# A change to a kernel

A Trainium2 kernel in raw Bass for eight cores. Each change is traced through the code before it is run; then its result is given, and at the end why.

## The inputs

From the reference program:

~~~python
kernel_name = 'mk_adaln_d1_jaxref_1024_f83685'
def setup_inputs(seed: int = 0):
    np.random.seed(seed)
    _w = jnp.asarray
    def _L0_attn_setup():
        import jax, jax.numpy as jnp
        import numpy as np
        B, S, D_IN = (4, 2048, 1024)
        D_Q = D_K = D_V = 1024
        key = jax.random.key(seed)
        ks = jax.random.split(key, 6)
        s = lambda d: 1.0 / np.sqrt(d)
        return {'x': jax.random.normal(ks[0], (B, S, D_IN), dtype=jnp.float32), 'Wk': jax.random.normal(ks[1], (D_K, D_IN), dtype=jnp.float32) * s(D_IN), 'Wq': jax.random.normal(ks[2], (D_Q, D_IN), dtype=jnp.float32) * s(D_IN), 'Wv': jax.random.normal(ks[3], (D_V, D_IN), dtype=jnp.float32) * s(D_IN), 'Wa': jax.random.normal(ks[4], (D_Q, D_K), dtype=jnp.float32) * s(D_K), 'Wb': jax.random.normal(ks[5], (D_V, D_V), dtype=jnp.float32) * s(D_V)}
    _L0_attn_in = _L0_attn_setup()
    def _L0_ffn_setup():
        import jax, jax.numpy as jnp
        import numpy as np
        BITS = 8
        LORA_RANK = 16
        LORA_ALPHA = 32
        SCALING = LORA_ALPHA / LORA_RANK
        def fake_quant_weight(w, bits=BITS):
            qmax = 2.0 ** (bits - 1) - 1
            scale = jnp.max(jnp.abs(w)) / qmax
            wq = jnp.clip(jnp.round(w / scale), -qmax - 1, qmax) * scale
            return w + jax.lax.stop_gradient(wq - w)
        def qat_lora_linear(x, W, b, A, B):
            Wq = fake_quant_weight(W)
            base = jnp.einsum('bsi,oi->bso', x, Wq) + b
            lora = jnp.einsum('bsr,or->bso', jnp.einsum('bsi,ri->bsr', x, A), B)
            return base + SCALING * lora
        key = jax.random.key(seed)
        ks = jax.random.split(key, 9)
        d, f = (1024, 4096)
        s_in = 1.0 / np.sqrt(d)
        s_ff = 1.0 / np.sqrt(f)
        return {'hidden_states': jax.random.normal(ks[0], (4, 2048, d), jnp.float32), 'W_fc': jax.random.normal(ks[1], (f, d), jnp.float32) * s_in, 'b_fc': jnp.zeros((f,), jnp.float32), 'A_fc': jax.random.normal(ks[2], (LORA_RANK, d), jnp.float32) * s_in, 'B_fc': jnp.zeros((f, LORA_RANK), jnp.float32), 'W_proj': jax.random.normal(ks[3], (d, f), jnp.float32) * s_ff, 'b_proj': jnp.zeros((d,), jnp.float32), 'A_proj': jax.random.normal(ks[4], (LORA_RANK, f), jnp.float32) * s_ff, 'B_proj': jnp.zeros((d, LORA_RANK), jnp.float32)}
    _L0_ffn_in = _L0_ffn_setup()
    _L0_c = _w((lambda *s: np.random.randn(*s).astype(np.float32) * 0.05)(4, 1024))
    _L0_wmod = _w((lambda *s: np.random.randn(*s).astype(np.float32) * 0.05)(1024, 6 * 1024) * (1024 ** -0.5))
    _d = {
        "L0_attn_x": _L0_attn_in["x"],
        "L0_attn_Wk": _L0_attn_in["Wk"],
        "L0_attn_Wq": _L0_attn_in["Wq"],
        "L0_attn_Wv": _L0_attn_in["Wv"],
        "L0_attn_Wa": _L0_attn_in["Wa"],
        "L0_attn_Wb": _L0_attn_in["Wb"],
        "L0_ffn_W_fc": _L0_ffn_in["W_fc"],
        "L0_ffn_b_fc": _L0_ffn_in["b_fc"],
        "L0_ffn_A_fc": _L0_ffn_in["A_fc"],
        "L0_ffn_B_fc": _L0_ffn_in["B_fc"],
        "L0_ffn_W_proj": _L0_ffn_in["W_proj"],
        "L0_ffn_b_proj": _L0_ffn_in["b_proj"],
        "L0_ffn_A_proj": _L0_ffn_in["A_proj"],
        "L0_ffn_B_proj": _L0_ffn_in["B_proj"],
        "L0_c": _L0_c,
        "L0_wmod": _L0_wmod,
    }
    _x0 = _d["L0_attn_x"]
    _d["L0_attn_x"] = jax.random.normal(jax.random.fold_in(jax.random.key(seed), 1), (4, 4096, 1024), dtype=_x0.dtype)
    del _x0
    return _d
~~~

## The kernel

This version passes the check below. Parts that the changes do not touch are left out, as marked.

~~~python
import numpy as np
import ml_dtypes
import concourse.bass as bass
import concourse.mybir as mybir
from concourse.bass_utils import run_bass_kernel_spmd
from concourse.alu_op_type import AluOpType as OP
from contextlib import ExitStack
F32 = mybir.dt.float32
BF16 = mybir.dt.bfloat16
AF = mybir.ActivationFunctionType
AX = mybir.AxisListType
S, OWN, D, FF, R = 4096, 2048, 1024, 4096, 16
NCH = 8
NQT = 16
NKT = 32
MAGIC = 12582912.0
SEG = ("sa", "ca", "ga", "sb", "cb", "gb")
SEG_COL = {"sa": 0, "ca": 1, "ga": 2, "sb": 3, "cb": 4, "gb": 5}
MACS = [8, 0, 8, 8, 8] + [0] * 11
AMAX_A = [0, 0, 3, 3, 3, 4, 4, 4, 4] + [0] * 7
AMAX_B = [0, 0, 2, 2, 2, 9, 8, 8, 8] + [0] * 7
QUANT_A = [0] * 10 + [5, 5, 5, 5, 5, 5]
QUANT_B = [0] * 9 + [6, 5, 5, 5, 5, 5, 3]
I_FIN = 9
N_EARLY = 6
NQO = 6
LOADS = []
FREED = []
SLOT = []
RING0 = (0, 1, 2, 3, 10, 11, 12, 13, 4, 5, 6, 7)
RING1 = (4, 5, 6, 7, 0, 1, 2, 3)
def _stage(kind, k, sem, count, slot):
    LOADS.append((kind, k))
    FREED.append((sem, count))
    SLOT.append(slot)
def _wm(k, slot):
    _stage("wm", k, "mac", k + 1, slot)
def _x(k, slot):
    _stage("x", k, "xnp" if k % 2 else "xn", k // 2 + 1, slot)
for _c in range(8):
    _stage("wa", _c, "wa", _c + 1, RING0[len(LOADS) % 12])
    _stage("wq", _c, "wq", _c + 1, RING0[len(LOADS) % 12])
for _c in range(8):
    _stage("wk", _c, "wk", _c + 1, RING0[len(LOADS) % 12])
for _k in range(4):
    _x(_k, RING0[len(LOADS) % 12])
for _k in range(16):
    _wm(_k, RING0[len(LOADS) % 12])
    if _k % 4 == 3:
        _x(4 + _k // 4, RING0[len(LOADS) % 12])
for _k in range(8, 32):
    _x(_k, RING1[len(LOADS) % 8])
N_X = len(LOADS)
for _k in range(8):
    _wm(16 + _k, len(LOADS) % 4)
for _c in range(8):
    _stage("wb", _c, "wb", _c + 1, len(LOADS) % 4)
for _c in range(8):
    _stage("wv", _c, "wv", _c + 1, len(LOADS) % 4)
N_START = len(LOADS)
RING = (0, 1, 2, 3, 8, 9)
_n = {"wm": 24, "am": 0, "qz": 0}
def _fill(kind, count):
    for _ in range(count):
        k = _n[kind]
        sem = {"wm": "mac", "am": "amx", "qz": "qz2"}[kind]
        _stage(kind, k, sem, k + 1, RING[(len(LOADS) - N_START) % 6])
        _n[kind] = k + 1
N_IT = []
for _i in range(NQT):
    _fill("am", AMAX_A[_i])
    _fill("qz", QUANT_A[_i])
    if _i >= 2:
        _fill("wm", MACS[_i])
    _fill("am", AMAX_B[_i])
    _fill("qz", QUANT_B[_i])
    if _i == NQT - 1:
        for _k in range(4):
            _stage("lo", _k, "lora", _k + 1, (8, 9, 2, 3)[_k])
    N_IT.append(len(LOADS))
PLACE = {what: n for n, what in enumerate(LOADS)}
BEFORE, USES = [], []
for _m in range(len(LOADS)):
    _same = [j for j in range(_m) if SLOT[j] == SLOT[_m]]
    BEFORE.append(_same[-1] if _same else None)
    USES.append(len(_same) + 1)
SEMS = (
    "ld0", "kset", "silu", "st0", "st1", "st2", "st3", "st4", "st5", "st6", "st7", "st8", "st9", "st10", "st11", "st12", "st13",
    "wa", "wq", "wk", "wv", "wb", "mac", "mpe", "mev", "gbst",
    "t2mm", "t2a", "mmm", "ma", "vmm", "vev",
    "bns", "lnv", "lstd", "rstd", "nmean", "xn", "xnp", "xtr", "kfe", "hown", "qmm", "qev",
    "qb0", "qb1", "qb2", "qb3", "ql0", "ql1",
    "sA", "sB", "mA", "nm", "expA", "expB", "corr", "resc", "linv",
    "trA", "trB", "tAe", "tBe", "pv", "ahv", "aht", "ahe", "op", "x1v", "ln2",
    "xr", "x1s0", "x1s1", "x1s2", "x1s3",
    "gmx", "amx", "amr", "amst", "amg", "fin", "lora", "qz1", "qz2",
    "qf0", "qf1", "qf2", "qf3", "qf4", "qf5", "qp0", "qp1", "qp2", "qp3", "qp4", "qp5",
    "std2", "rs2", "wf0", "wf1", "wf2", "wf3", "wf4", "wf5", "wf6", "wf7",
    "wp0", "wp1", "wp2", "wp3", "gbl", "gbs", "fx0", "fx1", "fxn", "ftr", "fh2",
    "l1mm", "l1e", "fc", "gelu", "l2mm", "l2e", "pj", "pjm", "rl0", "rl1", "radd",
    "outv", "outd0", "outd1",
)
def build():
    nc = bass.Bass("TRN2", target_bir_lowering=False, dynamic_dma_scratch_size=4096)
    def dram(name, shape, dt, kind):
        return nc.dram_tensor(name, shape, dt, kind=kind).ap()
    def din(name, shape, dt=F32):
        return dram(name, shape, dt, "ExternalInput")
    x_in = din("x_in", [S, D])
    ccol_in = din("ccol_in", [128, 8])
    wmod_in = din("wmod_in", [D, 6 * D])
    wk_in = din("wk_in", [D, D])
    wq_in = din("wq_in", [D, D])
    wv_in = din("wv_in", [8, 128, 1024])
    wa_in = din("wa_in", [D, D])
    wbT_in = din("wbT_in", [D, D])
    wfcT_in = din("wfcT_in", [D, FF])
    wpjT_in = din("wpjT_in", [FF, D])
    bfc_in = din("bfc_in", [128, 32])
    bpj_in = din("bpj_in", [1, D])
    lora_in = din("lora_in", [4, 128, 1024])
    idb_in = din("idb_in", [128, 128], BF16)
    out_hbm = dram("out", [OWN, D], F32, "ExternalOutput")
    x1_hbm = dram("x1_sc", [OWN, D], F32, "Internal")
    q_hbm = dram("q_sc", [NQT, 128, NCH, 128], BF16, "Internal")
    wfq_hbm = dram("wfq_sc", [D, FF], BF16, "Internal")
    wpq_hbm = dram("wpq_sc", [FF, D], BF16, "Internal")
    gb_hbm = dram("gb_sc", [1, D], F32, "Internal")
    am_hbm = dram("am_sc", [128, 2], F32, "Internal")
    es = ExitStack()
    def sb(name, cols, dt=F32):
        return es.enter_context(nc.sbuf_tensor(name, [128, cols], dt))
    KF = sb("KF", 32768, BF16)
    VT = sb("VT", 32768, BF16)
    R2 = sb("R2", 8192, BF16)
    R1 = sb("R1", 8192, BF16)
    R3 = sb("R3", 8192, BF16)
    ST = sb("ST", 4096)
    XR = sb("XR", 1024)
    MA = sb("MA", 2048)
    BC = sb("BC", 2304)
    QS = sb("QS", 2048, BF16)
    idb = sb("idb", 128, BF16)
    ones = sb("ones", 128)
    epsc = sb("epsc", 1)
    ccol = sb("ccol", 8)
    scol = sb("scol", 8)
    bfc = sb("bfc", 32)
    cols = {n: sb(n + "_col", 8) for n in ("sa", "ca", "sb", "cb")}
    bst = sb("bst", 24)
    mv = sb("mv", 64)
    std1 = sb("std1", 32)
    rstd1 = sb("rstd1", 32)
    nmr1 = sb("nmr1", 32)
    mv2 = sb("mv2", 32)
    std2 = sb("std2", 16)
    rstd2 = sb("rstd2", 16)
    mcol = sb("mcol", 16)
    lcol = sb("lcol", 16)
    amt = sb("amt", 64)
    amr = sb("amr", 2)
    amg = sb("amg", 2)
    inv = sb("inv", 2)
    inv2 = sb("inv2", 2)
    qsc = sb("qsc", 2)
    def stg(n):
        t = SLOT[n]
        if t < 4:
            return ST[:, t * 1024:(t + 1) * 1024]
        if t < 8:
            return R2[:, (t - 4) * 2048:(t - 3) * 2048].bitcast(F32)
        if t < 10:
            return R3[:, (t - 8) * 2048:(t - 7) * 2048].bitcast(F32)
        return VT[:, 8192 + (t - 10) * 2048:8192 + (t - 9) * 2048].bitcast(F32)
    wa_sb, wq_sb = VT[:, 16384:24576], VT[:, 24576:32768]
    wk_sb, t2_sb = KF[:, 16384:24576], KF[:, 24576:32768]
    wb_sb, wv_sb = R3[:], R1[:]
    m_sb, wvb = R1[:], R1[:]
    alphaA, alphaB, alphaT = R2[:, 0:2048], R2[:, 2048:4096], R2[:, 4096:8192]
    acc = [MA[:, 0:1024], MA[:, 1024:2048]]
    ga_bc = BC[:, 0:1024]
    amb = BC[:, 0:256]
    ah = BC[:, 1024:1536].bitcast(BF16)
    ahT = BC[:, 1536:2048].bitcast(BF16)
    qout = [MA[:, 0:512].bitcast(BF16), MA[:, 512:1024].bitcast(BF16)] + [
        R3[:, 4096 + j * 1024:4096 + (j + 1) * 1024] for j in range(4)]
    afc = BC[:, 0:512].bitcast(BF16)
    bfcB = BC[:, 512:1024].bitcast(BF16)
    apj = BC[:, 2048:2304].bitcast(BF16)
    bpjB = MA[:, 1024:1536].bitcast(BF16)
    l1 = MA[:, 1536:1792].bitcast(BF16)
    l2 = MA[:, 1792:2048].bitcast(BF16)
    hid_tiles = [R2, R1]
    gbs_bc, gbb_bc = ST[:, 2048:3072], ST[:, 3072:4096]
    res = [MA[:, 0:1024], XR[:]]
    tmp = BC[:, 1024:1536]
    def hid(oc):
        return hid_tiles[oc // 16][:, (oc % 16) * 512:(oc % 16 + 1) * 512]
    def q_bank(n):
        return n % 4 if n < 24 else 4 + n % 2
    def head_bank(t):
        return BTA if t == 14 else BTB
    def proj_bank(t):
        return 0 if t == 14 else BO
    def ff_bank(kt):
        return 2 + kt % 2 if kt < 4 else BTA + kt % 2
    def tokens_after(n):
        if n < 8:
            return 8 + n // 2 if n % 2 == 1 else None
        return n + 4 if n < 24 else None
    def qring(n):
        t = n % 8
        if t < 4:
            return BC[:, 1024 + t * 256:1024 + (t + 1) * 256].bitcast(BF16)
        return XR[:, (t - 4) * 256:(t - 3) * 256].bitcast(BF16)
    def h2(tb):
        return R3[:, (tb % 2) * 4096:(tb % 2 + 1) * 4096]
    def kf(half, ic, t0, n):
        o = half * 16384 + ic * 2048 + t0
        return KF[:, o:o + n]
    def kf_tile(kt):
        half, t0 = kt // 16, (kt % 16) * 128
        return KF[:, half * 16384:(half + 1) * 16384].rearrange(
            "p (i t) -> p i t", i=8)[:, :, t0:t0 + 128]
    PS = es.enter_context(nc.psum_tensor("PS", [128, 4096], F32))
    def bank(b):
        return PS[:, b * 512:(b + 1) * 512]
    def bankT(b):
        return PS[:, b * 512:(b + 1) * 512].bitcast(BF16)
    pE = PS[:, 0:2048]
    pO = PS[:, 2048:3072]
    BO, BTA, BTB = 4, 6, 7
    COL_BANK = {0: 4, 1: 5, 3: 7, 4: 7}
    sm = {n: es.enter_context(nc.semaphore("s_" + n)) for n in SEMS}
    def st_wait(e, n):
        e.wait_ge(sm["st%d" % SLOT[n]], 16 * USES[n])
    def seg_src(k):
        seg, kc = SEG[k // 8], k % 8
        c0 = SEG_COL[seg] * 1024
        return wmod_in[kc * 128:(kc + 1) * 128, c0:c0 + 1024]
    def w_src(k):
        if k < 32:
            ic, fq = k // 4, k % 4
            return wfcT_in[ic * 128:(ic + 1) * 128, fq * 1024:(fq + 1) * 1024]
        return wpjT_in[(k - 32) * 128:(k - 31) * 128, :]
    def w_dst(k):
        if k < 32:
            ic, fq = k // 4, k % 4
            return wfq_hbm[ic * 128:(ic + 1) * 128, fq * 1024:(fq + 1) * 1024]
        return wpq_hbm[(k - 32) * 128:(k - 31) * 128, :]
    def src_of(kind, k):
        if kind == "wm":
            return seg_src(k)
        if kind == "x":
            return x_in[k * 128:(k + 1) * 128, :]
        if kind in ("am", "qz"):
            return w_src(k)
        if kind == "lo":
            return lora_in[k]
        if kind == "wv":
            return wv_in[k]
        w = {"wa": wa_in, "wq": wq_in, "wk": wk_in, "wb": wbT_in}[kind]
        return w[k * 128:(k + 1) * 128, :]
    def qstore_sem(k):
        return "q%s%d" % ("f" if k < 32 else "p", k % NQO)
    def qstore_count(k):
        return sum(1 for j in range(0 if k < 32 else 32, k + 1) if j % NQO == k % NQO)
    def all_stored(e, ks):
        for j in range(NQO):
            e.wait_ge(sm[qstore_sem(max(k for k in ks if k % NQO == j))],
                      16 * qstore_count(max(k for k in ks if k % NQO == j)))
    with nc.Block() as blk:
        @blk.sync
        def _(e):
            e.dma_start(out=ccol[:], in_=ccol_in).then_inc(sm["ld0"], 16)
            e.dma_start(out=idb[:], in_=idb_in).then_inc(sm["ld0"], 16)
            e.dma_start(out=bfc[:], in_=bfc_in).then_inc(sm["ld0"], 16)
            def load(n):
                if BEFORE[n] is not None:
                    e.wait_ge(sm[FREED[BEFORE[n]][0]], FREED[BEFORE[n]][1])
                if SLOT[n] in (8, 9) and BEFORE[n] is None:
                    e.wait_ge(sm["vmm"], 16)
                e.dma_start(out=stg(n), in_=src_of(*LOADS[n])
                            ).then_inc(sm["st%d" % SLOT[n]], 16)
            n_q = PLACE[("x", 20)]
            for n in range(n_q):
                load(n)
            e.wait_ge(sm["qb0"], 16 * 8)
            for i in range(2):
                e.dma_start(out=QS[:, i * 1024:(i + 1) * 1024], in_=q_hbm[i]
                            ).then_inc(sm["ql%d" % i], 16)
            for n in range(n_q, N_START):
                load(n)
            n = N_START
            for i in range(NQT):
                if i >= 1 and i + 1 < NQT:
                    e.wait_ge(sm["sB"], i)
                    if (i + 1) % 4 == 0:
                        e.wait_ge(sm["qb%d" % ((i + 1) // 4)], 16 * 8)
                    p = (i + 1) % 2
                    e.dma_start(out=QS[:, p * 1024:(p + 1) * 1024], in_=q_hbm[i + 1]
                                ).then_inc(sm["ql%d" % p], 16)
                while n < N_IT[i]:
                    load(n)
                    n += 1
            wf3 = wfq_hbm.rearrange("(i p) f -> p i f", p=128)
            kf3 = KF[:].rearrange("p (i f) -> p i f", i=8)
            def wf_load(j):
                e.dma_start(out=kf3[:, :, j * 512:(j + 1) * 512],
                            in_=wf3[:, :, j * 512:(j + 1) * 512]).then_inc(sm["wf%d" % j], 16)
            def fx_load(kt):
                if kt >= 2:
                    e.wait_ge(sm["fxn"], kt - 1)
                e.dma_start(out=ST[:, (kt % 2) * 1024:(kt % 2 + 1) * 1024],
                            in_=x1_hbm[kt * 128:(kt + 1) * 128, :]
                            ).then_inc(sm["fx%d" % (kt % 2)], 16)
            e.wait_ge(sm["qz2"], 64)
            e.wait_ge(sm["x1s0"], 64)
            fx_load(0)
            fx_load(1)
            all_stored(e, range(32))
            e.wait_ge(sm["sB"], NQT)
            e.wait_ge(sm["hown"], 4)
            wf_load(0)
            wf_load(1)
            e.wait_ge(sm["gbst"], 16)
            e.wait_ge(sm["lora"], 4)
            e.dma_start(out=gbs_bc, in_=gb_hbm.to_broadcast([128, D])
                        ).then_inc(sm["gbl"], 16)
            e.dma_start(out=gbb_bc, in_=bpj_in.to_broadcast([128, D])).then_inc(sm["gbl"], 16)
            wf_load(2)
            fx_load(2)
            wf_load(3)
            fx_load(3)
            for j in range(4, 8):
                wf_load(j)
            all_stored(e, range(32, 64))
            e.wait_ge(sm["pv"], NQT)
            wp3 = wpq_hbm.rearrange("(h p) o -> p h o", p=128)
            vt3 = VT[:].rearrange("p (h o) -> p h o", h=32)
            for j in range(4):
                e.dma_start(out=vt3[:, j * 8:(j + 1) * 8, :], in_=wp3[:, j * 8:(j + 1) * 8, :]
                            ).then_inc(sm["wp%d" % j], 16)
            for tb in range(4):
                for tt in range(4):
                    kt = tb * 4 + tt
                    s = kt % 2
                    if tb < 3:
                        if tt == 0:
                            e.wait_ge(sm["x1s%d" % (tb + 1)], 64)
                        fx_load(kt + 4)
                    if kt >= 2:
                        e.wait_ge(sm["outd%d" % s], 16 * (kt // 2))
                    if kt == 1:
                        e.wait_ge(sm["x1s3"], 64)
                        e.wait_ge(sm["ln2"], 16)
                    e.dma_start(out=res[s], in_=x1_hbm[kt * 128:(kt + 1) * 128, :]
                                ).then_inc(sm["rl%d" % s], 16)
        @blk.gpsimd
        def _(e):
            e.memset(ones[:], 1.0)
            e.memset(epsc[:], 1e-5).then_inc(sm["kset"], 1)
            def cast(kind, c, dst):
                n = PLACE[(kind, c)]
                st_wait(e, n)
                e.tensor_copy(out=dst[:, c * 1024:(c + 1) * 1024], in_=stg(n)
                              ).then_inc(sm[kind], 1)
            for c in range(8):
                cast("wq", c, wq_sb)
            for c in range(8):
                cast("wk", c, wk_sb)
            e.wait_ge(sm["qmm"], 32)
            for c in range(8):
                cast("wb", c, wb_sb)
            for c in range(8):
                cast("wv", c, wv_sb)
            def quant_store(k):
                e.wait_ge(sm["qz2"], k + 1)
                e.dma_start(out=w_dst(k), in_=qout[k % NQO]).then_inc(sm[qstore_sem(k)], 16)
            qk = 0
            for i in range(NQT + 2):
                t = i - 2
                if i == 5:
                    e.wait_ge(sm["mev"], 6)
                    e.dma_start(out=gb_hbm, in_=ga_bc[0:1, :]).then_inc(sm["gbst"], 16)
                if t >= 0:
                    if t == 0:
                        for b in range(4):
                            e.wait_ge(sm["qb%d" % b], 16 * 8)
                    else:
                        e.wait_ge(sm["x1s%d" % ((t - 1) // 4)], 16 * ((t - 1) % 4 + 1))
                        e.wait_ge(sm["ln2"], t)
                    e.dma_start(out=XR[:], in_=x_in[t * 128:(t + 1) * 128, :]
                                ).then_inc(sm["xr"], 16)
                if i == I_FIN:
                    e.wait_ge(sm["amr"], 2)
                    e.dma_start(out=am_hbm, in_=amr[:]).then_inc(sm["amst"], 16)
                    e.wait_ge(sm["amst"], 16)
                    e.wait_ge(sm["gbst"], 16)
                    e.dma_start(out=amb, in_=am_hbm.rearrange("p m -> (p m)")[None, :]
                                .to_broadcast([128, 256])).then_inc(sm["amg"], 16)
                if t >= 0:
                    e.wait_ge(sm["x1v"], 2 * (t + 1))
                    e.dma_start(out=x1_hbm[t * 128:(t + 1) * 128, :], in_=XR[:]
                                ).then_inc(sm["x1s%d" % (t // 4)], 16)
                if i < NQT:
                    for _j in range(QUANT_A[i] + QUANT_B[i]):
                        quant_store(qk)
                        qk += 1
            e.wait_ge(sm["gbs"], 2)
            for kt in range(16):
                s = kt % 2
                e.wait_ge(sm["rl%d" % s], 16 * (kt // 2 + 1))
                e.tensor_tensor(out=res[s], in0=res[s], in1=gbb_bc, op=OP.add
                                ).then_inc(sm["radd"], 1)
                if kt >= 1:
                    e.wait_ge(sm["outv"], 2 * kt)
                    e.dma_start(out=out_hbm[(kt - 1) * 128:kt * 128, :], in_=res[(kt - 1) % 2]
                                ).then_inc(sm["outd%d" % ((kt - 1) % 2)], 16)
            e.wait_ge(sm["outv"], 32)
            e.dma_start(out=out_hbm[15 * 128:16 * 128, :], in_=res[1]
                        ).then_inc(sm["outd1"], 16)
            e.wait_ge(sm["outd0"], 16 * 8)
            e.wait_ge(sm["outd1"], 16 * 8)
            e.engine_nop()
        @blk.vector
        def _(e):
            def mac(k):
                n = PLACE[("wm", k)]
                seg, kc = k // 8, k % 8
                st_wait(e, n)
                if kc == 0:
                    if seg >= 2:
                        e.wait_ge(sm["mpe"], seg - 1)
                    if k == 0:
                        e.wait_ge(sm["silu"], 1)
                    e.tensor_scalar(out=acc[seg % 2], in0=stg(n), scalar1=scol[:, 0:1],
                                    scalar2=None, op0=OP.mult).then_inc(sm["mac"], 1)
                else:
                    e.wait_ge(sm["mac"], k)
                    e.scalar_tensor_tensor(out=acc[seg % 2], in0=stg(n),
                                           scalar=scol[:, kc:kc + 1], in1=acc[seg % 2],
                                           op0=OP.mult, op1=OP.add).then_inc(sm["mac"], 1)
            def col_evict(seg):
                e.wait_ge(sm["mpe"], seg + 1)
                e.tensor_scalar(out=cols[SEG[seg]][:], in0=bank(COL_BANK[seg])[:, 0:8],
                                scalar1=1.0 if SEG[seg] in ("ca", "cb") else 0.0,
                                scalar2=None, op0=OP.add).then_inc(sm["mev"], 1)
            def gate_evict(seg, nself):
                e.wait_ge(sm["mpe"], seg + 1)
                e.tensor_copy(out=ga_bc, in_=pO).then_inc(sm["gmx"], 1)
                e.wait_ge(sm["gmx"], 3 * nself - 2)
                e.scalar_tensor_tensor(out=acc[seg % 2], in0=ga_bc, scalar=-1.0, in1=ga_bc,
                                       op0=OP.mult, op1=OP.max).then_inc(sm["gmx"], 1)
                e.tensor_scalar(out=ga_bc, in0=ga_bc, scalar1=0.0, scalar2=2.0, op0=OP.is_ge,
                                op1=OP.mult)
                e.wait_ge(sm["gmx"], 3 * nself - 1)
                e.tensor_scalar(out=acc[seg % 2], in0=acc[seg % 2], scalar1=0.25, scalar2=None, op0=OP.max
                                ).then_inc(sm["gmx"], 1)
                e.wait_ge(sm["gmx"], 3 * nself)
                e.scalar_tensor_tensor(out=ga_bc, in0=ga_bc, scalar=-1.0, in1=acc[seg % 2],
                                       op0=OP.add, op1=OP.mult).then_inc(sm["mev"], 1)
            def ln_stats(k):
                n = PLACE[("x", k)]
                st_wait(e, n)
                o = (k % 2) * 12
                e.bn_stats(out=bst[:, o:o + 6], in_=stg(n)[:, 0:512])
                e.bn_stats(out=bst[:, o + 6:o + 12], in_=stg(n)[:, 512:1024]
                           ).then_inc(sm["bns"], 1)
                e.wait_ge(sm["bns"], k + 1)
                e.bn_aggr(out=mv[:, 2 * k:2 * k + 2], in_=bst[:, o:o + 12]).then_inc(sm["lnv"], 1)
            def ln_apply(k):
                n = PLACE[("x", k)]
                e.wait_ge(sm["lstd"], k + 1)
                e.reciprocal(out=rstd1[:, k:k + 1], in_=std1[:, k:k + 1]).then_inc(sm["rstd"], 1)
                e.wait_ge(sm["rstd"], k + 1)
                if k % 2 == 1:
                    e.scalar_tensor_tensor(out=nmr1[:, k:k + 1], in0=mv[:, 2 * k:2 * k + 1],
                                           scalar=-1.0, in1=rstd1[:, k:k + 1], op0=OP.mult,
                                           op1=OP.mult).then_inc(sm["nmean"], 1)
                else:
                    if k == 8:
                        e.wait_ge(sm["xnp"], 4)
                    if k == 16:
                        e.wait_ge(sm["t2mm"], 16)
                    e.tensor_scalar(out=VT[:, k * 1024:(k + 1) * 1024], in0=stg(n),
                                    scalar1=mv[:, 2 * k:2 * k + 1], scalar2=rstd1[:, k:k + 1],
                                    op0=OP.subtract, op1=OP.mult).then_inc(sm["xn"], 1)
            def own_block(b):
                e.wait_ge(sm["kfe"], 4 * (b + 1))
                if b == 0:
                    e.wait_ge(sm["mev"], 2)
                if b >= 2:
                    e.wait_ge(sm["qmm"], 8 * (b - 1))
                for ic in range(8):
                    i_ = e.tensor_scalar(out=R3[:, (b % 2) * 4096 + ic * 512:
                                                (b % 2) * 4096 + (ic + 1) * 512],
                                         in0=kf(0, ic, b * 512, 512),
                                         scalar1=cols["ca"][:, ic:ic + 1],
                                         scalar2=cols["sa"][:, ic:ic + 1],
                                         op0=OP.mult, op1=OP.add)
                i_.then_inc(sm["hown"], 1)
            for k in range(4):
                ln_stats(k)
                if k >= 1:
                    ln_apply(k - 1)
            for j in range(16):
                mac(j)
                if j % 4 == 3:
                    k = 4 + j // 4
                    ln_stats(k)
                    ln_apply(k - 1)
                if j == 13:
                    col_evict(0)
            ln_apply(7)
            col_evict(1)
            own_block(0)
            for k in range(8, 32):
                ln_stats(k)
                if k > 8:
                    ln_apply(k - 1)
                if k in (9, 14, 21):
                    own_block({9: 1, 14: 2, 21: 3}[k])
            ln_apply(31)
            def amax(k):
                n = PLACE[("am", k)]
                st_wait(e, n)
                e.tensor_reduce(out=amt[:, k:k + 1], in_=stg(n), axis=AX.X, op=OP.max,
                                apply_absolute_value=True).then_inc(sm["amx"], 1)
            def quant1(k):
                n = PLACE[("qz", k)]
                st_wait(e, n)
                e.tensor_scalar(out=stg(n), in0=stg(n), scalar1=inv[:, k // 32:k // 32 + 1],
                                scalar2=MAGIC, op0=OP.mult, op1=OP.add).then_inc(sm["qz1"], 1)
            def scales():
                e.wait_ge(sm["amx"], 64)
                for m in range(2):
                    e.tensor_reduce(out=amr[:, m:m + 1], in_=amt[:, m * 32:(m + 1) * 32],
                                    axis=AX.X, op=OP.max).then_inc(sm["amr"], 1)
            def scales2():
                e.wait_ge(sm["amg"], 16)
                e.tensor_reduce(out=amg[:], in_=amb.rearrange("p (q m) -> p m q", m=2),
                                axis=AX.X, op=OP.max).then_inc(sm["fin"], 1)
                e.wait_ge(sm["fin"], 1)
                e.reciprocal(out=inv2[:], in_=amg[:]).then_inc(sm["fin"], 1)
                e.tensor_scalar(out=qsc[:], in0=amg[:], scalar1=1.0 / 127.0, scalar2=None,
                                op0=OP.mult).then_inc(sm["fin"], 1)
                e.wait_ge(sm["fin"], 2)
                e.tensor_scalar(out=inv[:], in0=inv2[:], scalar1=127.0, scalar2=None,
                                op0=OP.mult).then_inc(sm["fin"], 1)
                e.tensor_scalar(out=inv2[:], in0=inv2[:], scalar1=254.0, scalar2=None,
                                op0=OP.mult).then_inc(sm["fin"], 1)
                e.wait_ge(sm["fin"], 5)
            def lora_ops():
                e.memset(l1, 0.0)
                e.memset(l2, 0.0)
                for k, (dst, w, sc) in enumerate(((afc, 1024, None), (bfcB, 1024, inv2[:, 0:1]),
                                                  (apj, 512, None), (bpjB, 1024, inv2[:, 1:2]))):
                    n = PLACE[("lo", k)]
                    st_wait(e, n)
                    if sc is None:
                        e.tensor_copy(out=dst, in_=stg(n)[:, 0:w]).then_inc(sm["lora"], 1)
                    else:
                        e.tensor_scalar(out=dst, in0=stg(n)[:, 0:w], scalar1=sc, scalar2=None,
                                        op0=OP.mult).then_inc(sm["lora"], 1)
            def head_scale(t):
                e.wait_ge(sm["aht"], t + 1)
                for ic in range(8):
                    i_ = e.tensor_scalar(out=ahT[:, ic * 128:(ic + 1) * 128],
                                         in0=bankT(head_bank(t))[:, ic * 128:(ic + 1) * 128],
                                         scalar1=cols["ca"][:, ic:ic + 1],
                                         scalar2=cols["sa"][:, ic:ic + 1],
                                         op0=OP.mult, op1=OP.add)
                i_.then_inc(sm["ahe"], 1)
# ... lines 575 to 587 left out
            def sums(t):
                c, m = (t % 2) * 8, (t % 2) * 8
                e.wait_ge(sm["expB"], t + 1)
                e.scalar_tensor_tensor(out=lcol[:, c + 2:c + 3], in0=lcol[:, c:c + 1],
                                       scalar=mcol[:, m + 4:m + 5], in1=lcol[:, c + 1:c + 2],
                                       op0=OP.mult, op1=OP.add).then_inc(sm["linv"], 1)
                e.wait_ge(sm["linv"], 2 * t + 1)
                e.reciprocal(out=lcol[:, c + 3:c + 4], in_=lcol[:, c + 2:c + 3]
                             ).then_inc(sm["linv"], 1)
            def evict_a(i, g):
                b_ = BTB if i == NQT - 1 and g == 1 else BTA
                e.wait_ge(sm["trA"], 2 * i + g + 1)
                e.tensor_copy(out=alphaT[:, g * 1024:(g + 1) * 1024], in_=bankT(b_)
                              ).then_inc(sm["tAe"], 1)
            def ff_norm(kt):
                e.wait_ge(sm["fx%d" % (kt % 2)], 16 * (kt // 2 + 1))
                if kt >= 2:
                    e.wait_ge(sm["ftr"], kt - 1)
                e.tensor_scalar(out=QS[:, (kt % 2) * 1024:(kt % 2 + 1) * 1024],
                                in0=ST[:, (kt % 2) * 1024:(kt % 2 + 1) * 1024],
                                scalar1=mv2[:, 2 * kt:2 * kt + 1], scalar2=rstd2[:, kt:kt + 1],
                                op0=OP.subtract, op1=OP.mult).then_inc(sm["fxn"], 1)
# ... lines 610 to 624 left out
            def ff_l1(tb):
                e.wait_ge(sm["l1mm"], tb + 1)
                e.tensor_copy(out=l1, in_=bank(BTA)).then_inc(sm["l1e"], 1)
            mk, ak, qk = 16, 0, 0
            for i in range(NQT):
                m = (i % 2) * 8
                if i >= 1:
# ... lines 632 to 662 left out
                for _j in range(QUANT_B[i]):
                    quant1(qk)
                    qk += 1
                if i == NQT - 1:
                    lora_ops()
                e.wait_ge(sm["sB"], i + 1)
                e.tensor_reduce(out=mcol[:, m + 2:m + 3], in_=pE, axis=AX.X, op=OP.max,
                                negate=True).then_inc(sm["nm"], 1)
# ... lines 671 to 679 left out
                if i == 1:
                    for g in range(16):
# ... lines 682 to 685 left out
                        e.tensor_tensor(out=wvb[:, o:o + 512],
                                        in0=bank((6, 7, 4, 5)[g % 4]),
                                        in1=ga_bc[:, (g % 2) * 512:(g % 2 + 1) * 512], op=OP.mult
                                        ).then_inc(sm["vev"], 1)
                if i == NQT - 1:
                    e.wait_ge(sm["rs2"], 1)
                    ff_norm(0)
# ... lines 693 to 750 left out
        def _(e):
            e.wait_ge(sm["ld0"], 48)
            e.activation(out=scol[:], in_=ccol[:], func=AF.Silu).then_inc(sm["silu"], 1)
            def cast(kind, c, dst):
                n = PLACE[(kind, c)]
                st_wait(e, n)
                e.activation(out=dst[:, c * 1024:(c + 1) * 1024], in_=stg(n), func=AF.Copy
                             ).then_inc(sm[kind], 1)
            def std_dev(k):
                e.wait_ge(sm["lnv"], k + 1)
                e.activation(out=std1[:, k:k + 1], in_=mv[:, 2 * k + 1:2 * k + 2], func=AF.Sqrt,
                             bias=epsc[:, 0:1]).then_inc(sm["lstd"], 1)
            def keys(k):
                e.wait_ge(sm["xtr"], k + 1)
                if k == 16:
                    e.wait_ge(sm["mmm"], 16)
                e.activation(out=kf_tile(k),
                             in_=bankT(BTA + k % 2).rearrange("p (i t) -> p i t", i=8),
                             func=AF.Copy).then_inc(sm["kfe"], 1)
            def ln_apply(k):
                n = PLACE[("x", k)]
                st_wait(e, n)
                e.wait_ge(sm["nmean"], k // 2 + 1)
                if k == 17:
                    e.wait_ge(sm["t2mm"], 16)
                e.activation(out=VT[:, k * 1024:(k + 1) * 1024], in_=stg(n), func=AF.Identity,
                             scale=rstd1[:, k:k + 1], bias=nmr1[:, k:k + 1]
                             ).then_inc(sm["xnp"], 1)
            def queries(n):
                oc = n % 8
                e.wait_ge(sm["qmm"], n + 1)
                if n >= 8 and n % 8 == 0:
                    e.wait_ge(sm["qb%d" % (n // 8 - 1)], 16 * 8)
                e.activation(out=qring(n), in_=bank(q_bank(n)), func=AF.Copy,
                             scale=cols["ca"][:, oc:oc + 1]).then_inc(sm["qev"], 1)
            def query_store(n):
                b, oc = n // 8, n % 8
                e.wait_ge(sm["qev"], n + 1)
                e.dma_start(out=q_hbm[b * 4:(b + 1) * 4, :, oc, :].rearrange("a p q -> p a q"),
                            in_=qring(n).rearrange("p (a q) -> p a q", a=4)
                            ).then_inc(sm["qb%d" % b], 16)
            def fold1(g):
                e.wait_ge(sm["t2mm"], g + 1)
                e.activation(out=t2_sb[:, g * 512:(g + 1) * 512], in_=bank(g % 8), func=AF.Copy
                             ).then_inc(sm["t2a"], 1)
            def fold2(g):
                e.wait_ge(sm["mmm"], g + 1)
                e.activation(out=m_sb[:, g * 512:(g + 1) * 512], in_=bank(g % 6), func=AF.Copy
                             ).then_inc(sm["ma"], 1)
# ... lines 800 to 827 left out
            def next_tokens(k):
                if k + 3 < 32:
                    std_dev(k + 3)
                if k + 2 < 32 and k % 2 == 1:
                    ln_apply(k + 2)
                keys(k)
# ... lines 834 to 843 left out
            def evict_b(i, g):
                e.wait_ge(sm["trB"], 2 * i + g + 1)
                o = 2048 + g * 1024
                b_ = BTB if i == NQT - 1 and g == 1 else BTA
                e.activation(out=alphaT[:, o:o + 1024], in_=bankT(b_), func=AF.Copy
                             ).then_inc(sm["tBe"], 1)
            def quant2(k):
                e.wait_ge(sm["qz1"], k + 1)
                if k >= NQO:
                    e.wait_ge(sm[qstore_sem(k - NQO)], 16 * qstore_count(k - NQO))
                if k == 0:
                    e.wait_ge(sm["mev"], 6)
                e.activation(out=qout[k % NQO], in_=stg(PLACE[("qz", k)]), func=AF.Copy,
                             bias=-MAGIC).then_inc(sm["qz2"], 1)
            def heads(i):
                c = (i % 2) * 8
                e.wait_ge(sm["pv"], i + 1)
                e.wait_ge(sm["linv"], 2 * i + 2)
                if i >= 1:
                    e.wait_ge(sm["aht"], i)
                e.activation(out=ah, in_=pO, func=AF.Copy, scale=lcol[:, c + 3:c + 4]
                             ).then_inc(sm["ahv"], 1)
            qk = 0
            for i in range(NQT):
                m, c = (i % 2) * 8, (i % 2) * 8
                if i >= 1:
# ... lines 870 to 921 left out
            for tb in range(4):
                for oc in range(32):
                    e.wait_ge(sm["fc"], tb * 32 + oc + 1)
                    if tb == 0 and oc == 0:
                        e.wait_ge(sm["pv"], 16)
                    if tb == 0 and oc == 16:
                        e.wait_ge(sm["op"], 32)
# ... lines 929 to 938 left out
        def _(e):
            def mm(out, lhsT, rhs, k, n):
                return e.matmul(out=out, lhsT=lhsT, rhs=rhs, start=(k == 0), stop=(k == n - 1))
            def t2(g, c):
                kc, h = g // 2, g % 2
                return mm(bank(g % 8), wa_sb[:, c * 1024 + kc * 128:c * 1024 + (kc + 1) * 128],
                          wq_sb[:, c * 1024 + h * 512:c * 1024 + (h + 1) * 512], c, 8)
# ... lines 946 to 957 left out
            def tokens(k):
                e.wait_ge(sm["xnp" if k % 2 else "xn"], k // 2 + 1)
                if k == 0:
                    e.wait_ge(sm["ld0"], 48)
                if k >= 2:
                    e.wait_ge(sm["kfe"], k - 1)
                for ic in range(8):
                    i_ = e.transpose(out=bankT(BTA + k % 2)[:, ic * 128:(ic + 1) * 128],
                                     in_=VT[:, k * 1024 + ic * 128:k * 1024 + (ic + 1) * 128],
                                     identity=idb[:])
                i_.then_inc(sm["xtr"], 1)
# ... lines 969 to 981 left out
            def mod_cols(seg):
                e.wait_ge(sm["mac"], 8 * (seg + 1))
                for ic in range(8):
                    i_ = e.matmul(out=bank(COL_BANK[seg])[:, ic:ic + 1],
                                  lhsT=acc[seg % 2][:, ic * 128:(ic + 1) * 128],
                                  rhs=ones[:, 0:1], start=True, stop=True)
                i_.then_inc(sm["mpe"], 1)
            def mod_gate(seg):
                e.wait_ge(sm["mac"], 8 * (seg + 1))
                for h in range(2):
                    i_ = e.matmul(out=bank(BO + h), lhsT=ones[:],
                                  rhs=acc[seg % 2][:, h * 512:(h + 1) * 512],
                                  start=True, stop=True)
                i_.then_inc(sm["mpe"], 1)
            def vfold(ic):
                for h in range(2):
                    b_ = (6, 7, 4, 5)[(2 * ic + h) % 4]
                    for c in range(8):
                        i_ = mm(bank(b_),
                                wv_sb[:, ic * 1024 + c * 128:ic * 1024 + (c + 1) * 128],
                                wb_sb[:, c * 1024 + h * 512:c * 1024 + (h + 1) * 512], c, 8)
                    i_.then_inc(sm["vmm"], 1)
            def query_mm(n):
                b, oc = n // 8, n % 8
                if oc == 0:
                    e.wait_ge(sm["hown"], b + 1)
                if n >= 4 and n < 24:
                    e.wait_ge(sm["qev"], n - 3)
                elif n >= 26:
                    e.wait_ge(sm["qev"], n - 1)
                for ic in range(8):
                    i_ = mm(bank(q_bank(n)), m_sb[:, ic * 1024 + oc * 128:ic * 1024 + (oc + 1) * 128],
                            R3[:, (b % 2) * 4096 + ic * 512:(b % 2) * 4096 + (ic + 1) * 512],
                            ic, 8)
                i_.then_inc(sm["qmm"], 1)
# ... lines 1017 to 1030 left out
            def scores(i, half, part):
                p = i % 2
                for oc in (2 * part, 2 * part + 1):
                    for jb in range(4):
                        i_ = mm(bank(jb), QS[:, p * 1024 + oc * 128:p * 1024 + (oc + 1) * 128],
                                kf(half, oc, jb * 512, 512), oc, 8)
                if part == 3:
                    i_.then_inc(sm["sB" if half else "sA"], 1)
            def flip(alpha, g, sem, b_=BTA):
                for j in range(8):
                    jb = g * 8 + j
                    i_ = e.transpose(out=bankT(b_)[:, j * 128:(j + 1) * 128],
                                     in_=alpha[:, jb * 128:(jb + 1) * 128], identity=idb[:])
                i_.then_inc(sm[sem], 1)
            def values(i, j0, j1):
                for jc in range(j0, j1):
                    for vc in range(2):
                        i_ = mm(bank(BO + vc), alphaT[:, jc * 128:(jc + 1) * 128],
                                VT[:, jc * 1024 + vc * 512:jc * 1024 + (vc + 1) * 512], jc, 32)
                if j1 == 32:
                    i_.then_inc(sm["pv"], 1)
            def heads_t(t):
                e.wait_ge(sm["ahv"], t + 1)
                for ic in range(8):
                    i_ = e.transpose(out=bankT(head_bank(t))[:, ic * 128:(ic + 1) * 128],
                                     in_=ah[:, ic * 128:(ic + 1) * 128], identity=idb[:])
                i_.then_inc(sm["aht"], 1)
            def out_proj(t):
                e.wait_ge(sm["ahe"], t + 1)
                for vc in range(2):
                    for ic in range(8):
                        i_ = mm(bank(proj_bank(t) + vc), ahT[:, ic * 128:(ic + 1) * 128],
                                wvb[:, ic * 1024 + vc * 512:ic * 1024 + (vc + 1) * 512], ic, 8)
                    i_.then_inc(sm["op"], 1)
            e.wait_ge(sm["qev"], 24)
            e.wait_ge(sm["kfe"], 16)
            for i in range(NQT):
                e.wait_ge(sm["ql%d" % (i % 2)], 16 * (i // 2 + 1))
                if i == 5:
# ... lines 1070 to 1135 left out
                flip(alphaA, 0, "trA")
                if i == NQT - 1:
                    flip(alphaA, 1, "trA", BTB)
                if i >= 2:
                    values(i - 1, 28, 32)
                if i < NQT - 1:
                    e.wait_ge(sm["tAe"], 2 * i + 1)
                    flip(alphaA, 1, "trA")
            def ff_tokens(kt):
                e.wait_ge(sm["fxn"], kt + 1)
                if kt >= 2:
                    e.wait_ge(sm["fh2"], kt - 1)
                for ic in range(8):
                    i_ = e.transpose(out=bankT(ff_bank(kt))[:, ic * 128:(ic + 1) * 128],
                                     in_=QS[:, (kt % 2) * 1024 + ic * 128:
                                            (kt % 2) * 1024 + (ic + 1) * 128], identity=idb[:])
                i_.then_inc(sm["ftr"], 1)
            def ff_l1(tb):
                e.wait_ge(sm["fh2"], 4 * (tb + 1))
                if tb == 0:
                    e.wait_ge(sm["lora"], 4)
                for ic in range(8):
                    i_ = mm(bank(BTA), afc[:, ic * 128:(ic + 1) * 128],
                            h2(tb)[:, ic * 512:(ic + 1) * 512], ic, 8)
                i_.then_inc(sm["l1mm"], 1)
            def ff_group(tb, G):
# ... lines 1162 to 1170 left out
                if tb == 0:
                    e.wait_ge(sm["wf%d" % G], 16)
                for j in range(4):
                    e.matmul(out=bank((G * 4 + j) % 8),
                             lhsT=bfcB[32 * j:32 * (j + 1), G * 128:(G + 1) * 128],
                             rhs=l1[32 * j:32 * (j + 1), :], start=True, stop=False)
                for j in range(4):
# ... lines 1178 to 1182 left out
                    for ic in range(8):
                        o = ic * 4096 + oc * 128
                        i_ = e.matmul(out=bank(oc % 8), lhsT=KF[:, o:o + 128],
                                      rhs=h2(tb)[:, ic * 512:(ic + 1) * 512],
                                      start=False, stop=(ic == 7))
# ... lines 1188 to 1213 left out
            for tb in range(4):
# ... lines 1215 to 1222 left out
                for tt in range(4):
                    kt = tb * 4 + tt
                    for vc in range(2):
                        if kt > 0:
                            e.wait_ge(sm["pjm"], 2 * (kt - 1) + vc + 1)
                        for hc in range(32):
                            if tb == 0 and tt == 0 and vc == 0 and hc % 8 == 0:
                                e.wait_ge(sm["wp%d" % (hc // 8)], 16)
                            o = hc * 1024 + vc * 512
                            e.matmul(out=bank(BO + vc), lhsT=hid(hc)[:, tt * 128:(tt + 1) * 128],
                                     rhs=VT[:, o:o + 512], start=(hc == 0), stop=False)
                        if tt == 0 and vc == 0:
                            e.wait_ge(sm["l2e"], 4 * (tb + 1))
# ... lines 1236 to 1248 left out
_NC_CACHE = {}
def _get_nc():
    if "nc" not in _NC_CACHE:
        _NC_CACHE["nc"] = build()
    return _NC_CACHE["nc"]
# ... lines 1254 to 1256 left out
    def f32(a):
        return np.ascontiguousarray(np.asarray(a, dtype=np.float32))
# ... lines 1259 to 1307 left out
~~~

## The check

Each version is built for the chip and then run in the instruction-level simulator with its race detector on. The run must end, and the outputs must be finite and agree with the reference within bounds. A version can fail by a data race, a semaphore race, a deadlock, NaN or inf, wrong values, a read of memory that it has not written, or a refusal by the build. The simulator fills memory that was never written with NaN and refuses most reads of bytes that still belong to an earlier tile.

## Change 1, to the kernel above

~~~diff
--- before.py
+++ after.py
@@ -7,6 +7,7 @@
 from contextlib import ExitStack
 F32 = mybir.dt.float32
 BF16 = mybir.dt.bfloat16
+I8 = mybir.dt.int8
 AF = mybir.ActivationFunctionType
 AX = mybir.AxisListType
 S, OWN, D, FF, R = 4096, 2048, 1024, 4096, 16
@@ -123,8 +124,8 @@
     out_hbm = dram("out", [OWN, D], F32, "ExternalOutput")
     x1_hbm = dram("x1_sc", [OWN, D], F32, "Internal")
     q_hbm = dram("q_sc", [NQT, 128, NCH, 128], BF16, "Internal")
-    wfq_hbm = dram("wfq_sc", [D, FF], BF16, "Internal")
-    wpq_hbm = dram("wpq_sc", [FF, D], BF16, "Internal")
+    wfq_hbm = dram("wfq_sc", [D, FF], I8, "Internal")
+    wpq_hbm = dram("wpq_sc", [FF, D], I8, "Internal")
     gb_hbm = dram("gb_sc", [1, D], F32, "Internal")
     am_hbm = dram("am_sc", [128, 2], F32, "Internal")
     es = ExitStack()
@@ -182,8 +183,8 @@
     amb = BC[:, 0:256]
     ah = BC[:, 1024:1536].bitcast(BF16)
     ahT = BC[:, 1536:2048].bitcast(BF16)
-    qout = [MA[:, 0:512].bitcast(BF16), MA[:, 512:1024].bitcast(BF16)] + [
-        R3[:, 4096 + j * 1024:4096 + (j + 1) * 1024] for j in range(4)]
+    qout = [MA[:, j * 256:(j + 1) * 256].bitcast(I8) for j in range(4)] + [
+        R3[:, 4096 + j * 512:4096 + (j + 1) * 512].bitcast(I8) for j in range(8)]
     afc = BC[:, 0:512].bitcast(BF16)
     bfcB = BC[:, 512:1024].bitcast(BF16)
     apj = BC[:, 2048:2304].bitcast(BF16)
@@ -303,11 +304,6 @@
                 while n < N_IT[i]:
                     load(n)
                     n += 1
-            wf3 = wfq_hbm.rearrange("(i p) f -> p i f", p=128)
-            kf3 = KF[:].rearrange("p (i f) -> p i f", i=8)
-            def wf_load(j):
-                e.dma_start(out=kf3[:, :, j * 512:(j + 1) * 512],
-                            in_=wf3[:, :, j * 512:(j + 1) * 512]).then_inc(sm["wf%d" % j], 16)
             def fx_load(kt):
                 if kt >= 2:
                     e.wait_ge(sm["fxn"], kt - 1)
@@ -318,29 +314,14 @@
             e.wait_ge(sm["x1s0"], 64)
             fx_load(0)
             fx_load(1)
-            all_stored(e, range(32))
             e.wait_ge(sm["sB"], NQT)
-            e.wait_ge(sm["hown"], 4)
-            wf_load(0)
-            wf_load(1)
             e.wait_ge(sm["gbst"], 16)
             e.wait_ge(sm["lora"], 4)
             e.dma_start(out=gbs_bc, in_=gb_hbm.to_broadcast([128, D])
                         ).then_inc(sm["gbl"], 16)
             e.dma_start(out=gbb_bc, in_=bpj_in.to_broadcast([128, D])).then_inc(sm["gbl"], 16)
-            wf_load(2)
             fx_load(2)
-            wf_load(3)
             fx_load(3)
-            for j in range(4, 8):
-                wf_load(j)
-            all_stored(e, range(32, 64))
-            e.wait_ge(sm["pv"], NQT)
-            wp3 = wpq_hbm.rearrange("(h p) o -> p h o", p=128)
-            vt3 = VT[:].rearrange("p (h o) -> p h o", h=32)
-            for j in range(4):
-                e.dma_start(out=vt3[:, j * 8:(j + 1) * 8, :], in_=wp3[:, j * 8:(j + 1) * 8, :]
-                            ).then_inc(sm["wp%d" % j], 16)
             for tb in range(4):
                 for tt in range(4):
                     kt = tb * 4 + tt
@@ -399,6 +380,24 @@
                     e.wait_ge(sm["gbst"], 16)
                     e.dma_start(out=amb, in_=am_hbm.rearrange("p m -> (p m)")[None, :]
                                 .to_broadcast([128, 256])).then_inc(sm["amg"], 16)
+                if i == NQT:
+                    all_stored(e, range(64))
+                    e.wait_ge(sm["sB"], NQT)
+                    e.wait_ge(sm["hown"], 4)
+                    wf3 = wfq_hbm.rearrange("(i p) f -> p i f", p=128)
+                    kf3 = KF[:].rearrange("p (i f) -> p i f", i=8)
+                    for j in range(8):
+                        e.dma_start(out=kf3[:, :, j * 512:(j + 1) * 512],
+                                    in_=wf3[:, :, j * 512:(j + 1) * 512]
+                                    ).then_inc(sm["wf%d" % j], 16)
+                if i == NQT + 1:
+                    e.wait_ge(sm["pv"], NQT)
+                    wp3 = wpq_hbm.rearrange("(h p) o -> p h o", p=128)
+                    vt3 = VT[:].rearrange("p (h o) -> p h o", h=32)
+                    for j in range(4):
+                        e.dma_start(out=vt3[:, j * 8:(j + 1) * 8, :],
+                                    in_=wp3[:, j * 8:(j + 1) * 8, :]
+                                    ).then_inc(sm["wp%d" % j], 16)
                 if t >= 0:
                     e.wait_ge(sm["x1v"], 2 * (t + 1))
                     e.dma_start(out=x1_hbm[t * 128:(t + 1) * 128, :], in_=XR[:]
~~~

### Trace

1. The diff, in order.
 - `I8 = mybir.dt.int8` is a new dtype name.
 - `wfq_hbm` and `wpq_hbm` become int8 DRAM tensors.
 - `qout` becomes twelve int8 views: four in MA columns 0 to 1023, eight in R3 from column 4096.
 - The sync engine loses `wf_load` and its eight calls, the `wp` loads, and the waits `all_stored(e, range(32))`, `hown` 4, `all_stored(e, range(32, 64))` and `pv` NQT.
 - The gpsimd loop gains, at `i == NQT`, `all_stored(e, range(64))`, `sB`, `hown` and eight `wf` loads; at `i == NQT + 1`, `pv` and four `wp` loads.

2. Sizes of `qout`. `MA[:, j*256:(j+1)*256].bitcast(I8)` is 256 × 4 = 1024 bytes, so 1024 int8 elements, matching the 1024 columns of `w_dst(k)`. An R3 slot is 512 × 2 = 1024 bytes, and the last ends at 4096 + 8·512 = 8192, the end of R3. `NQO` stays 6, so only entries 0 to 5 are used: MA 0:1024 and R3 4096:5120. The old entries covered the same MA range and a larger R3 range, and `quant2` keeps its `mev` 6 wait at k = 0 for MA. No new bytes are touched.

3. Do the values survive int8? `quant1` multiplies by `inv` = 127/absmax and adds MAGIC, leaving a rounded integer; `quant2` subtracts MAGIC. The range is −127 to 127, and a product slightly above 127 still rounds to 127. Bf16 holds these integers exactly after the reload. The stores are int8 to int8.

4. Is the int8 to bf16 load legal? The Trainium skill's DMA page ties a cast during DMA to the GpSimd queue, and these loads are issued on `blk.gpsimd`. `kf3[:, :, j*512:(j+1)*512]` keeps partitions in dim 0 and 8 × 512 within a row, as before. Each load is 128 × 8 = 1024 runs, about 64 per engine. The ring is shrunk by `dynamic_dma_scratch_size=4096`; at 16-byte descriptors over 16 partitions that is 4096 descriptors, so one load fits if the size is per partition.

5. Does `all_stored(e, range(64))` wait for both halves? For each residue j it takes the largest k with k % 6 = j, which is 58 to 63. `qstore_sem` then gives only `qp` names, so no `qf` semaphore is waited on here, although the `wf` loads read `wfq_hbm`. Suspicion: a DRAM race with stores 0 to 31.
 ACT runs `quant2(k)` with `e.wait_ge(sm[qstore_sem(k - NQO)], 16 * qstore_count(k - NQO))`. For k = 32 to 37 this waits for stores 26 to 31, the last of each residue, with full counts. It then raises `qz2`, and gpsimd's `quant_store(k)` waited for `qz2 >= k + 1` before the store. Gpsimd has therefore learnt, through ACT, that all `qf` stores landed. No DRAM race results.

6. Do the moved loads hang gpsimd? At i = 16, t = 14. The load of XR for tile 14 is issued first, then `all_stored`. QUANT_A sums to 30 and QUANT_B to 6 + 25 + 3 = 34, so all 64 stores were issued by i = 15. `sB` 16 comes from `scores(15, 1, 3)`; XR for tile 14 is already on its way, and gpsimd has passed the x1v waits through tile 13. At i = 17, XR for tile 15 is issued before the `pv` 16 wait. Neither wait needs the x1 store that follows it, on the printed lines.

7. KF and VT at the new place: `sB` 16 ends the score reads, `hown` 4 ends vector's reads of KF, and `pv` 16 ends the VT reads. PE still waits on `wf%d` and `wp%d`. These loads carry their guards with them.

8. What did the removed sync waits also guard? After them sync issues the `rl` loads. `res = [MA[:, 0:1024], XR[:]]`, so `rl0` at kt = 0 overwrites MA 0:1024, which is exactly `qout[0]` to `qout[3]`. Stores 60, 61, 62, 63 use k % 6 = 0, 1, 2, 3 and read those bytes. Formerly `all_stored(e, range(32, 64))` on sync put their completion before `rl0`.
 Sync now waits, before kt = 0, on `qz2` 64, `x1s0` 64, `sB` 16, `gbst`, `lora` 4, `fxn` up to 3 through `fx_load(4)`, and `x1s1` 64. `qz2` 64 says ACT has written the slot, not that the store has read it. The `lo` loads wait on staging slots freed, not on `qp`.

9. Does any of these carry stores 60 to 63? ACT's waits reach only store 63 − 6 = 57. The only wait left on 58 to 63 is gpsimd's at i = 16. What gpsimd publishes after it and before its own wait on `rl0` is: `wf`, the x1 stores of tiles 14 and 15 (`x1s3`), the XR load of tile 15 (`xr`), and `wp`. `x1s1` counts tiles 4 to 7, stored at i = 6 to 9, well before. `x1s3` is waited on only under `if kt == 1`, after `rl0`.
 The XR load of tile 14 precedes `all_stored` and was issued after the stores.

10. Remaining path: `fxn` 3, raised by vector's `ff_norm(2)`. It waits on `fx0` 32 and `ftr` 1, neither of which depends on gpsimd's new waits by its printed text. It would carry the order if vector had already waited on `xr` for tile 14 or 15. Lines 693 to 750 and the residual are left out. Printed evidence points the other way: `ff_bank` puts kt < 4 in banks 2 and 3, clear of 0 and 1 (`proj_bank(14)`), 4 and 5 (`BO`) and 6 and 7 (`head_bank`). That choice serves token blocks running while tiles 14 and 15 are still being finished. `ff_norm(0)` is also printed inside i = 15.

11. Other side: is R3 4096:5120 safe? `h2(1)` uses it in tb = 1, after PE has passed `wf0`, which follows `all_stored`. XR as `res[1]` keeps `x1s3` 64 and `ln2` 16. Only MA is bare.

12. Weighing: the int8 form, the cast and the loads hold. The fault is the sync load `rl0` writing MA 0:1024 with no visible wait that follows stores 60 to 63 out of it. In time those stores probably finish early, so values would stay right, but a detector of ordering should report it. The doubt is the unseen vector order. The forecast is a data race on MA.

Verdict before the run: it fails with a data race (chance of passing: 30 in 100).

### Result

The version failed with a data race.

~~~text
RaceCondition: Single-core race (core 0)
WRITE(MA) without proper synchronization with prior op READ(MA) that updates s_qp0 to 80, but this WRITE only waited on s_qp0 >= 64. Both are SDMA packets (numbered per (queue, engine) ring, over the whole run, in the order their producers registered them): prior is packets on SWDGE queue 0 (qPoolDynamic) engines 0,1,2,3,4,5,6,7,8,9,10,11,12,13,14,15 (#91 on engine 0); current is packets on HWDGE queue of SP (qSPDynamicHW) engines 0,1,2,3,4,5,6,7,8,9,10,11,12,13,14,15 (#278 on engine 0): different DMA queues, and nothing but a waited semaphore orders packets across queues. Remedy: wait the ear [cut]
Prior Instruction I-916 :  PL DMACopy out=[dt.int8@wpq_sc_set+3670016:[[1024, 128], [1, 1024]]] in=[dt.int8@MA_set:[[8192, 128], [1, 1024]]] queue=qPoolDynamic mode=Copy oob_is_err=True cce_op=AluOpType.bypass single_packet=False ant_dge_precooked=False  update:S[s_qp0]+=16
Current Instruction I-591 :  SP DMACopy out=[dt.float32@MA_set:[[2048, 128], [1, 1024]]] in=[dt.float32@x1_sc_set:[[1024, 128], [1, 1024]]] queue=qSPDynamicHW mode=Copy oob_is_err=True cce_op=AluOpType.bypass single_packet=False ant_dge_precooked=True  update:S[s_rl0]+=16
~~~

## Trying a fix

Steps 8 and 9 found it: I-916 is store 60 reading `qout[0]` in MA, count 5 on s_qp0 (80); I-591 is `rl0`, which inherits only store 54's 64. The removed `all_stored(e, range(32, 64))` must return to sync before `rl0`. The message's remedy is cut.

~~~diff
--- before.py
+++ after.py
@@ -323,4 +323,5 @@
             fx_load(2)
             fx_load(3)
+            all_stored(e, range(32, 64))
             for tb in range(4):
                 for tt in range(4):
~~~

Sync again waits for the last count of each of `qp0` to `qp5`, so stores 60 to 63 have read MA before `rl0` writes it. No cycle appears: gpsimd issues all 64 stores by i = 15, and the x1 loads for tiles 2 and 3 stay ahead of the wait. The remaining risk is a fault hidden behind this one: R3 reuse in `h2(1)`, the descriptor ring under the twelve cast loads, or an unprinted order that leaned on sync's old `pv` wait. Chance of passing: 85 in 100.

The patched version passed the check.

The run confirms that the restored wait closes the race and that no deadlock or hidden fault follows in the simulator; the patched version was not run on a chip. It cures the fault and keeps the int8 form and the moved loads. "must return to sync" is too strong: waits on `qp0` to `qp3` would cover MA, and those on `qp4` and `qp5` are extra there. It also holds `fx_load(4)` and the later sync loads until the last stores have completed.

## Why change 1 failed

The rule, from the message and the Trainium skill's DMA page: issuing one DMA before another does not order them across queues, and here, with no drain or barrier between the two, the order has to come from a waited completion semaphore. Before the change, sync's own wait on the last `wpq_hbm` stores came ahead of the load into `res[0]`, so it guarded MA as well as the `wp` loads. A chip has the same hazard: a late store could read x1 bytes as weights. Chip run: not run.

The trace in hindsight. The forecast was right. Steps 1, 8 and 9 decided it: the removed waits were listed, `rl0` was matched to MA 0:1024, and ACT's waits were shown to stop at store 57. One detail of step 9 is false: sync does not wait on `x1s3` only under `if kt == 1`, because `e.wait_ge(sm["x1s%d" % (tb + 1)], 64)` waits on it again at tb = 2. Both waits come after `rl0`, so the conclusion stands. Step 10 rested on left-out vector lines and inferred from `ff_bank` that `fxn` carries no order; the report settles that doubt. Step 11's R3 part leans on who writes `h2`, which is left out; the patched version passed with no report on R3. Step 12's "values would stay right" is a guess that no run tested. The trace named no second fault, and the pass showed none.

To carry over. When DMA loads move to another engine's queue, list every buffer that the waits moved with them protected on the old engine, and check that each later access there is still ordered after the earlier readers and writers of its destination, either by its engine's own wait on their completion or through a semaphore that another engine raises after such a wait, as in step 5.
